# A change to a kernel

A Trainium2 kernel in raw Bass. Each change is traced through the code before it is run; then its result is given, and at the end why.

## The inputs

The reference program's inputs, by name, type and shape:

~~~text
L0_attn_x: float32 [4, 512, 128]
L0_attn_W_in: float32 [576, 128]
L0_attn_dw_weight: float32 [256, 4]
L0_attn_dw_bias: float32 [256]
L0_attn_W_bc: float32 [4096, 256]
L0_attn_W_out: float32 [128, 256]
L0_attn_skip: float32 [256]
L0_attn_A_log: float32 [32, 32]
L0_attn_dt_bias: float32 [32]
L0_ffn_w1_w: float32 [512, 128]
L0_ffn_w1_s: float32 [512]
L0_ffn_w2_w: float32 [512, 128]
L0_ffn_w2_s: float32 [512]
L0_ffn_h1_w: float32 [512, 512]
L0_ffn_h1_s: float32 [512]
L0_ffn_h2_w: float32 [512, 512]
L0_ffn_h2_s: float32 [512]
L0_ffn_w3_w: float32 [128, 512]
L0_ffn_w3_s: float32 [128]
L1_attn_norm_w: float32 [128]
L1_attn_Wq: float32 [128, 1024]
L1_attn_Wkv: float32 [128, 2048]
L1_attn_Wout: float32 [1024, 128]
L1_attn_Wg: float32 [128, 16]
L1_ffn_w1_w: float32 [512, 128]
L1_ffn_w1_s: float32 [512]
L1_ffn_w2_w: float32 [512, 128]
L1_ffn_w2_s: float32 [512]
L1_ffn_h1_w: float32 [512, 512]
L1_ffn_h1_s: float32 [512]
L1_ffn_h2_w: float32 [512, 512]
L1_ffn_h2_s: float32 [512]
L1_ffn_w3_w: float32 [128, 512]
L1_ffn_w3_s: float32 [128]
~~~

## The kernel

This version passes the check below. Parts that the changes do not touch are left out, as marked.

~~~python
from contextlib import ExitStack
import concourse.bass as bass
from concourse import mybir
F32 = mybir.dt.float32
ACT = mybir.ActivationFunctionType
ALU = mybir.AluOpType
AX = mybir.AxisListType
P = 128
B, T, D = 4, 512, 128
TOK = B * T
TILES = TOK // P
TPB = T // P
DI, H, N, KC = 256, 32, 32, 4
DH = DI // H
G4 = 4
HG = H // G4
HN = G4 * N
# ... lines 18 to 21 left out
PREPARED = list(range(7, TILES * HG, HG))
# ... lines 23 to 26 left out
DT_MIN, DT_MAX, K_MAX, NORM_EPS, LN_EPS = 1e-4, 0.1, 0.5, 1e-8, 1e-5
RMS_EPS = 1.1920928955078125e-07
MASKED = -1e30
class Kernel:
    def __init__(self, nc, ctx, debug):
        self.nc = nc
        self.debug = debug
        self.banks = ctx.enter_context(nc.psum_tensor("banks", [P, 8, 512], F32))
        self.bank = [self.banks[:, i] for i in range(8)]
        self.x = ctx.enter_context(nc.sbuf_tensor("x", [P, TILES, D], F32))
        self.ident = ctx.enter_context(nc.sbuf_tensor("ident", [P, P], F32))
        self.ffn_loaded = [nc.alloc_semaphore(f"ffn_loaded{n}") for n in range(2)]
        self.att_loaded = nc.alloc_semaphore("att_loaded")
def tools(nc, ctx):
# ... lines 41 to 46 left out
    def sb(name, *shape):
        return ctx.enter_context(nc.sbuf_tensor(name, list(shape), F32))
    def sem(name):
        sems.append(nc.alloc_semaphore(name))
        return sems[-1]
    return sb, sem
def wait_alone(eng, sem, value, passed):
    eng.wait_ge(sem, value)
    eng.sem_inc(passed)
def front(k, m, ins, scratch):
    nc = k.nc
    with ExitStack() as ctx:
        sb, sem = tools(nc, ctx)
        PAD = KC - 1
        PCOL = 2 * H
# ... lines 62 to 66 left out
        std = sb("std", P, TILES)
        rstd = sb("rstd", P, TILES)
# ... lines 69 to 82 left out
        ab = early[:, 4608:6144].rearrange("p (a i g t) -> p a i g t", a=3, i=G4, g=HG)
# ... lines 84 to 99 left out
        s = {n: sem("fr_" + n) for n in (
            "w_loaded", "small_loaded", "a_loaded", "tri_set", "consts", "stats", "mv", "vare", "std", "rstd", "xn",
# ... lines 102 to 105 left out
        x_loaded = [sem(f"fr_x{b}") for b in range(B)]
        d_stored = [sem(f"fr_d_stored{r}") for r in range(2)]
        stored = [sem(f"fr_stored{r}") for r in range(RINGX)]
        pre_stored = [sem(f"fr_pre_stored{r}") for r in range(RPRE)]
        pre = sb("pre", P, RPRE, 4 * HN)
        BC_LOADS = (10, 12, 13, 14)
        bc_loaded = [sem(f"fr_bc_loaded{f}") for f in range(2)]
# ... lines 113 to 128 left out
        def _(sp):
            xr = ins["x"].rearrange("(t p) d -> p t d", p=P)
            for b in range(B):
                sp.dma_start(k.x[:, b * TPB:(b + 1) * TPB], xr[:, b * TPB:(b + 1) * TPB]).then_inc(x_loaded[b], 16)
            sp.dma_start(w_in[:], ins["w_in"]).then_inc(s["w_loaded"], 16)
            sp.dma_start(dtb[:], ins["dt_bias"].rearrange("(a h) -> a h", a=1).broadcast_to([P, H])
                         ).then_inc(s["small_loaded"], 16)
            sp.dma_start(alog[0:H, :], ins["A_log"]).then_inc(s["a_loaded"], 16)
            for hg in range(HG):
                al = ins["A_log"].rearrange("(f i j) n -> f j i n", f=2, i=G4)[hg // 4, hg % 4].unsqueeze(0)
                sp.dma_start(A[hg * TILES:(hg + 1) * TILES, :].rearrange("p (i n) -> p i n", n=N),
                             al.broadcast_to([TILES, G4, N])).then_inc(s["a_loaded"], 16)
            sp.dma_start(dwb, ins["dw"].unsqueeze(0).broadcast_to([P, DI, KC])
                         ).then_inc(s["small_loaded"], 16)
            sp.dma_start(db[:], ins["db"]).then_inc(s["small_loaded"], 16)
            sp.wait_ge(s["init"], 2)
            sp.dma_start(scratch["psi"][:, 0, :], X[:, SLOTS - 1, :]).then_inc(s["id_stored"], 16)
            _, pf_, pj_ = split(PREPARED[0])
            wide = ins["w_bc"].rearrange("(c p) (f i j a) -> p c f j i a", p=P, f=2, i=4, j=4)
            for c in range(2):
                sp.dma_start(wp[:, c].rearrange("p (i a) -> p i a", i=4), wide[:, c, pf_, pj_]).then_inc(s["wp_loaded"], 16)
            for i in range(NBLK):
                if i == 10:
# ... lines 152 to 157 left out
                    last = scratch["det"][:, P - 1, :].rearrange("t (g f) -> g t f", g=HG)
                    for hg in range(HG):
                        sp.dma_start(de[hg * TILES:(hg + 1) * TILES, 0], last[hg]).then_inc(s["de_loaded"], 16)
                if i in BC_LOADS:
                    f, c = divmod(BC_LOADS.index(i), 2)
                    o = slice(f * HG // 2 * 4 * HN, (f + 1) * HG // 2 * 4 * HN)
                    sp.dma_start(m["w_bc"][:, c, o], ins["w_bc"].rearrange("(c p) o -> p c o", p=P)[:, c, o]).then_inc(bc_loaded[f], 16)
# ... lines 165 to 178 left out
        def _(dve):
# ... lines 180 to 182 left out
            for hf in range(2):
# ... lines 184 to 192 left out
                dve.tensor_scalar(std[:, ts], mv[:, ts, 1], LN_EPS, None, ALU.add).then_inc(s["vare"], 1)
            for hf in range(2):
                ts = slice(hf * half, (hf + 1) * half)
                dve.wait_ge(s["std"], hf + 1)
                dve.reciprocal(rstd[:, ts], std[:, ts]).then_inc(s["rstd"], 1)
                dve.wait_ge(s["rstd"], hf + 1)
                for t in range(hf * half, (hf + 1) * half):
                    dve.tensor_scalar(xn[:, t, :], k.x[:, t, :], mv[:, t, 0:1], rstd[:, t:t + 1],
# ... lines 201 to 260 left out
            dve.wait_ge(s["de_loaded"], 16 * HG)
# ... lines 262 to 267 left out
            for row in range(2):
                for pair in range(2):
                    e = end[:, 2 * row * HN:(2 * row + 2) * HN].rearrange("p (c q h n) -> p q h c n", c=2, q=2, h=2)
                    dd = de[:, row].rearrange("p (q h n) -> p q h n", q=2, h=2)[:, pair]
                    dve.tensor_tensor(phi[:, pair, row].rearrange("p (h c n) -> p h c n", h=2, c=2), e[:, pair],
                                      dd.unsqueeze(2).broadcast_to([P, 2, 2, N]), ALU.mult).then_inc(s["phi"], 1)
        @block.tensor
        def _(pe):
            pe.wait_ge(s["consts"], 3)
            for t in range(TILES):
                pe.wait_ge(s["xn"], t + 1)
                pe.transpose(k.bank[t // TPB][:, t % TPB * P:(t % TPB + 1) * P], xn[:, t, :],
                             k.ident[:]).then_inc(s["xnT_ready"], 1)
# ... lines 281 to 292 left out
            for n in range(3):
                pe.wait_ge(s["ab"], 2 * n + 2)
                for h in range(G4):
                    mm = pe.transpose(ABB[n][:, h * P:(h + 1) * P], ab[:, n, h].rearrange("p g t -> p (g t)"), k.ident[:])
# ... lines 297 to 314 left out
            for g in range(TILES // 2):
# ... lines 316 to 319 left out
                for q in range(4):
                    t, c = 2 * g + q // 2, q % 2
                    mm = pe.transpose(BGB[g % 2][:, q * P:(q + 1) * P], m["valueT"][:, c, t * P:(t + 1) * P], k.ident[:])
                mm.then_inc(s["uT_ready"], 1)
            pe.wait_ge(s["pf"], 2)
            for g in range(B):
                if g >= 2:
                    pe.wait_ge(s["pfT_taken"], g - 1)
                for q in range(TPB):
                    mm = pe.transpose(PFB[g % 2][0:PCOL, q * P:(q + 1) * P], pf[:, g * TPB + q, :], k.ident[:])
# ... lines 330 to 348 left out
            for e, q in enumerate(PREPARED):
                t = split(q)[0]
# ... lines 351 to 362 left out
        def _(act):
            act.preload_act_table_set("sqrt_and_others")
            for hf in range(2):
                act.wait_ge(s["vare"], hf + 1)
                ts = slice(hf * TILES // 2, (hf + 1) * TILES // 2)
                act.activation(std[:, ts], std[:, ts], ACT.Sqrt).then_inc(s["std"], 1)
            act.preload_act_table_set("natural_log_exp_and_others")
            act.wait_ge(s["a_loaded"], 16 * (HG + 1))
# ... lines 371 to 421 left out
            def det_exp(t):
# ... lines 423 to 428 left out
                act.dma_start(scratch["det"][t], Dt[:, t % 2]).then_inc(d_stored[t % 2], 16)
# ... lines 430 to 460 left out
        def _(pool):
            pool.memset(k.ident[:], 0.0).then_inc(s["tri_set"], 1)
# ... lines 463 to 465 left out
            pool.affine_select(out=k.ident[:], in_=k.ident[:], compare_op=ALU.not_equal, fill=1.0, base=0,
# ... lines 467 to 473 left out
            for f in range(2):
                own = k.ident[0:PCOL, 0:PCOL].rearrange("p (z f i j) -> p z f j i", z=2, f=2, i=G4)[:, :, f]
                pool.tensor_tensor(emask[:, f * 16:(f + 1) * 16].rearrange("p (j i) -> p j i", i=G4), own[:, 0], own[:, 1],
# ... lines 477 to 498 left out
            def factor(c, f):
                return m["W"][:, :, 4 * f:4 * f + 4, c * G4:(c + 1) * G4]
# ... lines 501 to 520 left out
def split(q):
    t, r = divmod(q, HG)
    return t, r // 4, r % 4
def project_unit(pe, m, q, bank):
    t, f, j = split(q)
# ... lines 526 to 529 left out
def mix(k, m, ins, scratch, weights):
    nc = k.nc
    EARLY = TILES - TPB
    UNITS = TILES * HG
    PAIRS = UNITS // 2
    RL, RB, RC, RQ = 3, 3, 2, 4
    LEAD = 4
    DIAG = P + DH
    linked = [t for t in range(TILES) if t % TPB != TPB - 1]
    LINKS = len(linked)
    with ExitStack() as ctx:
        sb, sem = tools(nc, ctx)
        w_out = sb("w_out", P, 2, D)
        skip = sb("skip", P, 2)
        rec = sb("rec", P, RL, 2, 8, HN)
        dd = sb("dd", P, RL, 2, HN)
        sq = m["sq"]
        ss = sb("ss", P, 2, 2, 4 * G4)
        nr = sb("nr", P, 2, 2, 4 * G4)
        rn = sb("rn", P, 2, 2, 4 * G4)
        pp = sb("pp", P, 2, 8, HN)
        ct = sb("ct", P, RC, G4, 2 * N)
        bp = sb("bp", P, RB, 3, 2, G4, 2 * N)
        qk = sb("qk", P, RQ, 2, 2, P)
        uz = sb("uz", P, 2, 2, 4 * DIAG)
        hz = sb("hz", P, 2, 4 * DIAG)
        ent = sb("ent", P, LINKS, 2, P)
        pick = rec[:, RL - 1].rearrange("p u a n -> p (u a n)")[:, 0:2 * TILES * 4 * DH].rearrange(
            "p (f t e) -> p f t e", f=2, t=TILES)
        hT = sb("hT", P, 2, 2, 2 * N)
        gs = sb("gs", P, 2, 2 * N)
        tk = sb("tk", P, 2, 2, 2 * N)
        ygc = sb("ygc", P, 2, 2 * N + P)
        oc = sb("oc", P, D)
        yg = sb("yg", P, 2, 2, P)
        own = sb("own", P, 2, P)
        nmean = sb("mx_nmean", P, EARLY)
        var = sb("mx_var", P, EARLY)
        std = sb("mx_std", P, EARLY)
        rstd = sb("mx_rstd", P, EARLY)
        eps = sb("mx_eps", P, 1)
        junk = sb("mx_junk", P, D)
        rows = m["gateT"][:, 0].rearrange("p (t d) -> p t d", d=D)
        s = {n: sem("mx_" + n) for n in (
            "own", "bcp", "eps", "mean", "var", "std", "rstd", "row",
            "o_loaded", "bc", "sq", "ss", "root", "rn", "scaled", "prod", "bt", "ca", "ct", "tp", "qk", "s",
            "pm", "masked", "uz", "hz_clear", "yg", "gs", "tk", "hT", "turned", "hz", "yg_done", "out", "oc", "x", "ygc",
            "ent_ready", "ent", "pick")}
        loaded = [sem(f"mx_tl{r}") for r in range(RL)]
        back = sb("back", P, 2, 4 * HN)
        back_loaded = [sem(f"mx_back{r}") for r in range(2)]
        def projected(q):
            return q - sum(e < q for e in PREPARED)
        def fetched(q):
            return sum(e < q for e in PREPARED)
        TP, SE, SO, YG = k.bank[0], k.bank[1], k.bank[2], k.bank[3]
        SPARE = [TP, SE, SO]
        block = ctx.enter_context(nc.Block())
        def carried(t):
            return t % TPB != 0
        def passes_on(t):
            return t % TPB != TPB - 1
        def links(t, f):
            return 2 * linked.index(t) + f
        psi = scratch["psi"].rearrange("(g c) t f -> c t g f", g=HG)
        span = scratch["psi"].rearrange("(g c) t f -> c g (t f)", g=HG)[:, :, 2 * HN:2 * HN + P * REC].rearrange(
            "c g (t f) -> c t g f", f=REC)
        det = scratch["det"].rearrange("c t (g f) -> c t g f", g=HG)
        @block.sync
        def _(sp):
            sp.dma_start(w_out[:], ins["w_out"].rearrange("(c p) d -> p c d", p=P)).then_inc(s["o_loaded"], 16)
            sp.dma_start(skip[:], ins["skip"].rearrange("(c p) -> p c", p=P), allow_slow_non_contiguous=True).then_inc(s["o_loaded"], 16)
            for n in range(PAIRS):
                t, r = n // 4, n % RL
                g = slice(2 * (n % 4), 2 * (n % 4) + 2)
                if n == RL - 1:
                    sp.wait_ge(s["ent_ready"], LINKS // 2)
                if n >= RL:
                    sp.wait_ge(s["prod"], 2 * (n - RL) + 2)
                    sp.wait_ge(s["ct"], 2 * (n - RL) + 2)
                sp.dma_start(rec[:, r, :, 0:4].rearrange("p g c n -> p g (c n)"), span[t, :, g]).then_inc(loaded[r], 16)
                sp.dma_start(rec[:, r, :, 4:8].rearrange("p g c n -> p g (c n)"), psi[t, 1:P + 1, g]).then_inc(loaded[r], 16)
                sp.dma_start(dd[:, r], det[t, :, g]).then_inc(loaded[r], 16)
                if 2 * n + 5 in PREPARED:
                    e = PREPARED.index(2 * n + 5)
                    if e >= 2:
                        sp.wait_ge(s["bcp"], e - 1)
                    sp.dma_start(back[:, e % 2], scratch["bcs"][e]).then_inc(back_loaded[e % 2], 16)
            sp.wait_ge(s["bc"], projected(UNITS))
            load_ffn(sp, m, weights, k.ffn_loaded[0])
            sp.wait_ge(k.ffn_loaded[0], FFN_LOADS)
        @block.tensor
        def _(pe):
            def project(q):
                if q in PREPARED:
                    return
                if q >= 4:
                    pe.wait_ge(s["prod"], q - 3)
                project_unit(pe, m, q, k.bank[4 + q % 4][:]).then_inc(s["bc"], 1)
            def turn_both(q):
                pe.wait_ge(s["ct"], q + 1)
                pe.wait_ge(s["bt"], q + 1)
                if q >= 1:
                    pe.wait_ge(s["qk"], q)
                if q >= 10 and q % 4 == 2:
                    t, f, j = split(q - 7)
                    if passes_on(t):
                        pe.wait_ge(s["hz"], 2 * (links(t, f) + 1))
                    if f == 1:
                        pe.wait_ge(s["oc"], t + 1)
                for pair in range(2):
                    pe.transpose(TP[:, pair * P:(pair + 1) * P],
                                 ct[:, q % RC, 2 * pair:2 * pair + 2].rearrange("p i n -> p (i n)"), k.ident[:])
                for pair in range(2):
                    mm = pe.transpose(TP[:, (2 + pair) * P:(3 + pair) * P], bp[:, q // 2 % RB, 0, q % 2, 2 * pair:2 * pair + 2].rearrange("p l n -> p (l n)"),
                                      k.ident[:])
                mm.then_inc(s["tp"], 1)
            def scores(q):
                pe.wait_ge(s["qk"], q + 1)
                if q >= 2:
                    pe.wait_ge(s["pm"], q // 2 * 2)
                for pair in range(2):
                    for l in range(2):
                        lane = slice(64 * l, 64 * l + 64)
                        mm = pe.matmul((SE, SO)[l][:, (q % 2 * 2 + pair) * P:(q % 2 * 2 + pair + 1) * P], qk[lane, q % RQ, 1, pair],
                                       qk[lane, q % RQ, 0, pair])
                mm.then_inc(s["s"], 1)
            def outputs(q):
                t, f, j = split(q)
                pe.wait_ge(s["masked"], q // 2 + 1)
                if j == 0:
                    pe.wait_ge(s["uz"], 2 * t + 3)
                    if q > 0:
                        pe.wait_ge(s["ygc"], q // 4)
                    if carried(t):
                        pe.wait_ge(s["hz"], 2 * (links(t - 1, f) + 1))
                for i in range(4):
                    row = slice(32 * i, 32 * i + 32)
                    mm = pe.matmul(YG[row, 0:2 * N + P], uz[:, t % 2, f, P * j + 32 * i:P * j + 32 * i + 32], bp[:, q // 2 % RB, :, q % 2, i],
                                   start=(j == 0), stop=(j == 3 and not carried(t)))
                if carried(t):
                    for i in range(4):
                        row = slice(32 * i, 32 * i + 32)
                        mm = pe.matmul(YG[row, 2 * N:2 * N + P], hz[:, f, P * j + 32 * i:P * j + 32 * i + 32], qk[:, q % RQ, 0, i // 2],
                                       start=False, stop=(j == 3))
                if j == 1:
                    for i in range(4):
                        row = slice(32 * i, 32 * i + 32)
                        mm = pe.matmul(YG[row, 2 * N:2 * N + P], own[:, f, row], m["valueT"][:, f, t * P:(t + 1) * P],
                                       start=False, stop=False)
                mm.then_inc(s["yg"], 1)
            def expand(n):
                for q in range(2):
                    for f in range(2):
                        for i in range(4):
                            mm = pe.matmul(SPARE[n % 3][32 * i:32 * i + 32, (2 * q + f) * P:(2 * q + f + 1) * P],
                                           pick[:, f, linked[2 * n + q]],
                                           m["phi"][:, i // 2, :, (i % 2) * 2 * N:(i % 2 + 1) * 2 * N])
                mm.then_inc(s["ent_ready"], 1)
            def turn_state(t, f):
                pe.wait_ge(s["hT"], links(t, f) + 1)
                pe.transpose(TP[:, 0:P], hT[:, f].rearrange("p a n -> p (a n)"), k.ident[:]).then_inc(s["turned"], 1)
            def project_out(t):
                pe.wait_ge(s["yg_done"], 2 * t + 2)
                for f in range(2):
                    mm = pe.matmul(TP[:, P:2 * P], yg[:, t % 2, f], w_out[:, f], start=(f == 0), stop=(f == 1))
                mm.then_inc(s["out"], 1)
            pe.sem_inc(s["bc"], 4)
            pe.wait_ge(s["pick"], 2)
            for n in range(LINKS // 2):
                if n >= 3:
                    pe.wait_ge(s["ent"], n - 2)
                expand(n)
            pe.wait_ge(s["ent"], LINKS // 2)
            pe.wait_ge(s["o_loaded"], 32)
            pe.wait_ge(s["own"], 2)
            for p in range(2 - LEAD, PAIRS + 2):
                if 0 <= p < PAIRS:
                    scores(2 * p)
                    scores(2 * p + 1)
                for u in range(2):
                    if 0 <= p + 1 < PAIRS:
                        turn_both(2 * p + 2 + u)
                    if 2 <= p + LEAD < PAIRS:
                        project(2 * (p + LEAD) + u)
                if p >= 3 and p % 2 == 1:
                    t, f, j = split(2 * (p - 2))
                    pe.wait_ge(s["qk"], min(2 * p + 4, UNITS))
                    if passes_on(t):
                        turn_state(t, f)
                    if f == 1:
                        project_out(t)
                if 0 <= p < PAIRS:
                    outputs(2 * p)
                    outputs(2 * p + 1)
        @block.scalar
        def _(act):
            def square(g):
                q = 2 * g + 1
                if q in PREPARED:
                    e = PREPARED.index(q)
                    act.wait_ge(back_loaded[e % 2], 16 * (e // 2 + 1))
                    act.wait_ge(s["prod"], q - 3)
                    act.copy(k.bank[4 + q % 4][:], back[:, e % 2]).then_inc(s["bcp"], 1)
                    act.wait_ge(s["bcp"], e + 1)
                act.wait_ge(s["bc"], projected(2 * g + 2))
                if g >= 1:
                    act.wait_ge(s["ss"], g)
                act.activation(sq[:], k.banks[:, 4 + 2 * (g % 2):6 + 2 * (g % 2)], ACT.Square).then_inc(s["sq"], 1)
            def root(g):
                act.wait_ge(s["ss"], g + 1)
                if g >= 2:
                    act.wait_ge(s["rn"], 2 * (g - 2) + 1)
                act.activation(nr[:, g % 2], ss[:, g % 2], ACT.Sqrt).then_inc(s["root"], 1)
            def copy_qk(q):
                act.wait_ge(s["tp"], q + 1)
                if q >= RQ:
                    act.wait_ge(s["yg"], q - RQ + 1)
                act.copy(qk[:, q % RQ].rearrange("p a b t -> p (a b t)"), TP[:]).then_inc(s["qk"], 1)
            def copy_scores(p):
                act.wait_ge(s["s"], 2 * p + 2)
                if p >= RB:
                    act.wait_ge(s["yg"], 2 * (p - RB) + 2)
                for l in range(2):
                    act.copy(bp[:, p % RB, 1:].rearrange("p b u (a l) t -> p l (u a) b t", l=2)[:, l],
                             (SE, SO)[l][:].rearrange("p (a b t) -> p a b t", a=4, b=2)).then_inc(s["pm"], 1)
            def take(n):
                act.wait_ge(s["yg"], 4 * n + 4)
                if n >= 2:
                    act.wait_ge(s["yg_done"], n - 1)
                    t, f = divmod(n - 2, 2)
                    if passes_on(t):
                        act.wait_ge(s["gs"], links(t, f) + 1)
                act.copy(ygc[:, n % 2], YG[:, 0:2 * N + P]).then_inc(s["ygc"], 1)
            def spread_state(t, f):
                act.wait_ge(s["turned"], links(t, f) + 1)
                act.wait_ge(s["hz_clear"], 1)
                act.wait_ge(s["yg"], HG * t + 4 * f + 4)
                for l in range(2):
                    lane = slice(64 * l, 64 * l + 64)
                    src = TP[lane, 0:P].rearrange("p (a l j d) -> p a l j d", a=2, l=2, j=4)[:, :, l]
                    dst = hz[lane, f].rearrange("p (j e) -> p j e", e=DIAG)[:, :, 0:P].rearrange(
                        "p j (a l e) -> p l a j e", a=2, l=2)[:, l, :, :, 0:DH]
                    act.copy(dst, src).then_inc(s["hz"], 1)
            def moments(t):
                act.wait_ge(s["x"], t + 1)
                act.activation(junk[:], k.x[:, t], ACT.Copy, scale=-1.0 / D, accum_out=nmean[:, t:t + 1]).then_inc(s["mean"], 1)
                act.wait_ge(s["mean"], t + 1)
                act.activation(junk[:], k.x[:, t], ACT.Square, bias=nmean[:, t:t + 1],
                               accum_out=var[:, t:t + 1]).then_inc(s["var"], 1)
            def deviation(b):
                own = slice(b * TPB, (b + 1) * TPB)
                act.wait_ge(s["eps"], 1)
                act.wait_ge(s["var"], TPB * (b + 1))
                act.activation(std[:, own], var[:, own], ACT.Sqrt, scale=1.0 / D, bias=eps[:, 0:1]).then_inc(s["std"], 1)
            act.wait_ge(s["hz_clear"], 1)
            act.sem_inc(s["sq"], 1)
            root(0)
            square(1)
            for n in range(LINKS // 2):
                act.wait_ge(s["ent_ready"], n + 1)
                act.copy(ent[:, 2 * n:2 * n + 2].rearrange("p t f c -> p (t f c)"), SPARE[n % 3][:]).then_inc(s["ent"], 1)
            root(1)
            act.wait_ge(s["o_loaded"], 32)
            for f in range(2):
                act.mul(own[:, f], k.ident[:], skip[:, f:f + 1]).then_inc(s["own"], 1)
            for p in range(2 - LEAD, PAIRS + 2):
                if 0 <= p < PAIRS:
                    copy_scores(p)
                if 2 <= p + LEAD - 1 < PAIRS:
                    root(p + LEAD - 1)
                if 0 <= p + 1 < PAIRS:
                    copy_qk(2 * p + 2)
                    copy_qk(2 * p + 3)
                if p >= 3 and p % 2 == 1:
                    t, f, j = split(2 * (p - 2))
                    if f == 1:
                        act.wait_ge(s["out"], t + 1)
                    if passes_on(t):
                        spread_state(t, f)
                    if f == 1:
                        if t > 0:
                            act.wait_ge(s["x"], t)
                        act.copy(oc[:], TP[:, P:2 * P]).then_inc(s["oc"], 1)
                if 2 <= p + LEAD < PAIRS:
                    square(p + LEAD)
                if 0 <= p < PAIRS and p % 2 == 1:
                    take(p // 2)
                b, i = divmod(p - 20, 16)
                if 0 <= b < B - 1:
                    if i < TPB:
                        moments(b * TPB + i)
                    elif i == TPB:
                        deviation(b)
        @block.vector
        def _(dve):
            def reduce(g):
                dve.wait_ge(s["sq"], g + 1)
                if g >= 2:
                    dve.wait_ge(s["root"], g - 1)
                dve.tensor_reduce(ss[:, g % 2].rearrange("p u a -> p (u a)"), sq[:].rearrange("p u (a n) -> p (u a) n", n=N),
                                  AX.X, ALU.add).then_inc(s["ss"], 1)
            def scale(g):
                t, f, j = split(2 * g)
                hg = 4 * f + j
                b = g % 2
                dve.wait_ge(s["root"], g + 1)
                dve.scalar_tensor_tensor(out=rn[:, 0], in0=nr[:, b], scalar=NORM_EPS, in1=m["W"][:, t, hg:hg + 2],
                                         op0=ALU.add, op1=ALU.mult).then_inc(s["rn"], 1)
                dve.wait_ge(s["rn"], 2 * g + 1)
                dve.reciprocal(rn[:, 1], rn[:, 0]).then_inc(s["rn"], 1)
                dve.wait_ge(s["bc"], projected(2 * g + 2))
                if fetched(2 * g + 2):
                    dve.wait_ge(s["bcp"], fetched(2 * g + 2))
                dve.wait_ge(s["rn"], 2 * g + 2)
                bank = k.banks[:, 4 + 2 * b:6 + 2 * b].rearrange("p u (a n) -> p (u a) n", n=N)
                dve.tensor_tensor(bank, bank, rn[:, 1].rearrange("p u a -> p (u a)").unsqueeze(2).broadcast_to([P, 32, N]),
                                  ALU.mult).then_inc(s["scaled"], 1)
            def products(q):
                n = q // 2
                if q % 2 == 0:
                    dve.wait_ge(loaded[n % RL], 48 * (n // RL) + 48)
                dve.wait_ge(s["scaled"], q // 2 + 1)
                if q >= 2:
                    dve.wait_ge(s["bt"], q - 1)
                    dve.wait_ge(s["ca"], q - 1)
                sc = k.bank[4 + q % 4][:].rearrange("p (a n) -> p a n", n=HN)
                dve.tensor_tensor(pp[:, q % 2].rearrange("p (a c) n -> p a c n", c=2),
                                  sc.unsqueeze(2).broadcast_to([P, 4, 2, HN]),
                                  rec[:, n % RL, q % 2].rearrange("p (a c) n -> p a c n", c=2), ALU.mult).then_inc(s["prod"], 1)
            def state(t, f):
                n = links(t, f)
                dve.wait_ge(s["ygc"], 2 * t + f + 1)
                if carried(t):
                    dve.wait_ge(s["hT"], links(t - 1, f) + 1)
                    dve.tensor_tensor(gs[:, f], ygc[:, f, 0:2 * N], hT[:, f, 0], ALU.add).then_inc(s["gs"], 1)
                else:
                    dve.tensor_copy(gs[:, f], ygc[:, f, 0:2 * N]).then_inc(s["gs"], 1)
                dve.wait_ge(s["gs"], n + 1)
                dve.wait_ge(s["ent"], LINKS // 2)
                dve.tensor_tensor(tk[:, f], ent[:, linked.index(t), f].rearrange("p (r c) -> p r c", r=2),
                                  gs[:, f].unsqueeze(1).broadcast_to([P, 2, 2 * N]), ALU.mult).then_inc(s["tk"], 1)
                dve.wait_ge(s["tk"], n + 1)
                if n >= 2:
                    dve.wait_ge(s["turned"], n - 1)
                tv = tk[:, f].rearrange("p r (c n) -> p r c n", c=2)
                dve.tensor_tensor(hT[:, f].rearrange("p a (r n) -> p a r n", r=2),
                                  tv[:, :, 0].unsqueeze(1).broadcast_to([P, 2, 2, N]),
                                  tv[:, :, 1].unsqueeze(1).broadcast_to([P, 2, 2, N]), ALU.add).then_inc(s["hT"], 1)
            def evacuate(t, f):
                tok = slice(t * P, (t + 1) * P)
                dve.wait_ge(s["ygc"], 2 * t + f + 1)
                if t >= 2:
                    dve.wait_ge(s["out"], t - 1)
                dve.tensor_tensor(yg[:, t % 2, f], ygc[:, f, 2 * N:], m["gateT"][:, f, tok], ALU.mult).then_inc(s["yg_done"], 1)
            def invert(b):
                own = slice(b * TPB, (b + 1) * TPB)
                dve.wait_ge(s["std"], b + 1)
                dve.reciprocal(rstd[:, own], std[:, own]).then_inc(s["rstd"], 1)
            dve.memset(hz[:], 0.0).then_inc(s["hz_clear"], 1)
            dve.memset(eps[:], LN_EPS).then_inc(s["eps"], 1)
            reduce(0)
            scale(0)
            for q in range(UNITS):
                products(q)
                g = q // 2 + 1
                if g < PAIRS:
                    if q % 2 == 0:
                        reduce(g)
                    else:
                        scale(g)
                if q >= 10 and q % 4 == 2:
                    t, f, j = split(q - 7)
                    if passes_on(t):
                        state(t, f)
                    evacuate(t, f)
                if q % 2 == 0 and q // 2 % 16 == 12 and q // 2 >= 28:
                    invert(q // 32 - 1)
            evacuate(TILES - 1, 0)
            evacuate(TILES - 1, 1)
        @block.gpsimd
        def _(pool):
            def expand_u(t):
                for f in range(2):
                    if t >= 2:
                        pool.wait_ge(s["yg"], HG * (t - 1))
                    dst = uz[:, t % 2, f].rearrange("p (j e) -> p j e", e=DIAG)[:, :, 0:P].rearrange(
                        "p j (i e) -> p j i e", i=4)[:, :, :, 0:DH]
                    pool.tensor_copy(dst, m["u"][:, t, f * P:(f + 1) * P].rearrange("p (i j d) -> p j i d", i=4, j=4)
                                     ).then_inc(s["uz"], 1)
            def residual(t):
                pool.wait_ge(s["oc"], t + 1)
                pool.tensor_tensor(k.x[:, t], k.x[:, t], oc[:], ALU.add).then_inc(s["x"], 1)
            def normalise(t):
                pool.wait_ge(s["rstd"], t // TPB + 1)
                pool.wait_ge(s["yg_done"], 2 * t + 2)
                pool.tensor_scalar(rows[:, t], k.x[:, t], nmean[:, t:t + 1], rstd[:, t:t + 1], ALU.add,
                                   ALU.mult).then_inc(s["row"], 1)
            def mask(p):
                pool.wait_ge(s["pm"], 2 * p + 2)
                v = bp[:, p % RB, 1:].rearrange("p b u i t -> p b (u i) t")
                pool.affine_select(out=v, in_=v, compare_op=ALU.is_ge, fill=0.0, base=0,
                                   pattern=[[2 * N, 2], [0, 2 * G4], [1, 2 * N]], channel_multiplier=-1
                                   ).then_inc(s["masked"], 1)
            def combine(q):
                pr = pp[:, q % 2]
                pool.wait_ge(s["prod"], q + 1)
                if q // 2 >= RB:
                    pool.wait_ge(s["yg"], 2 * (q // 2 - RB) + 2)
                if q >= RC:
                    pool.wait_ge(s["tp"], q - RC + 1)
                cv = ct[:, q % RC].rearrange("p i (c n) -> p c i n", c=2)
                pool.tensor_tensor(cv, pr[:, 4:6].rearrange("p c (i n) -> p c i n", n=N),
                                   pr[:, 6:8].rearrange("p c (i n) -> p c i n", n=N), ALU.add).then_inc(s["ca"], 1)
                bv = bp[:, q // 2 % RB, 0, q % 2].rearrange("p i (c n) -> p c i n", c=2)
                pool.tensor_tensor(bv, pr[:, 1:3].rearrange("p c (i n) -> p c i n", n=N),
                                   pr[:, 3::-3].rearrange("p c (i n) -> p c i n", n=N), ALU.subtract).then_inc(s["bt"], 1)
                pool.wait_ge(s["ca"], q + 1)
                pool.tensor_tensor(cv, cv, dd[:, q // 2 % RL, q % 2].rearrange("p (i n) -> p i n", n=N).unsqueeze(1)
                                   .broadcast_to([P, 2, G4, N]), ALU.mult).then_inc(s["ct"], 1)
            for f in range(2):
                lanes = k.ident[:].rearrange("p (f j t) -> p f t j", f=2, j=4)[:, f]
                pool.tensor_copy(pick[:, f].rearrange("p t (j d) -> p t j d", j=4),
                                 lanes.unsqueeze(3).broadcast_to([P, TILES, 4, DH])).then_inc(s["pick"], 1)
            pool.memset(uz[:], 0.0).then_inc(s["uz"], 1)
            pool.wait_ge(s["uz"], 1)
            expand_u(0)
            expand_u(1)
            combine(0)
            for p in range(-1, PAIRS):
                if p + 1 < PAIRS:
                    combine(2 * p + 3)
                if p >= 0:
                    mask(p)
                if p + 2 < PAIRS:
                    combine(2 * p + 4)
                if p >= 7 and p % 4 == 3:
                    residual(p // 4 - 1)
                if p >= 4 and p % 4 == 1 and p // 4 + 1 < TILES:
                    expand_u(p // 4 + 1)
                if p >= 28 and p % 16 >= 12:
                    normalise(TPB * (p // 16 - 1) + p % 16 - 12)
            residual(TILES - 1)
FFN_LOADS = 16 * 7
def ffn_weights(m):
    flat = m["w_bc"][:].rearrange("p c o -> p (c o)")
    KH = HID // P
    return {
        "w12": flat[:, 0:1024].rearrange("p (a o) -> p a o", a=2),
# ... lines 979 to 983 left out
def load_ffn(sp, m, ins, loaded):
    w = ffn_weights(m)
    for j, n in enumerate(("w1", "w2")):
        sp.dma_start(w["w12"][:, j], ins[n]).then_inc(loaded, 16)
    sp.dma_start(w["s12"], ins["s12"]).then_inc(loaded, 16)
    for j, n in enumerate(("h1", "h2")):
        sp.dma_start(w["h12"][:, j], ins[n].rearrange("(c p) o -> p c o", p=P)).then_inc(loaded, 16)
    sp.dma_start(w["w3"], ins["w3"].rearrange("(c p) o -> p c o", p=P)).then_inc(loaded, 16)
    sp.dma_start(w["s3"], ins["s3"].rearrange("(a d) -> a d", a=1).broadcast_to([P, D])).then_inc(loaded, 16)
def ffn(k, m, layer, attention_ins=None, out=None):
# ... lines 994 to 997 left out
    NEXT = 2 * TPB if attention_ins is not None else 0
# ... lines 999 to 1006 left out
    with ExitStack() as ctx:
        sb, sem = tools(nc, ctx)
# ... lines 1009 to 1011 left out
        loaded = k.ffn_loaded[layer]
# ... lines 1013 to 1019 left out
        std = sb(f"std{tag}", P, TPB + NEXT)
        rstd = sb(f"rstd{tag}", P, TPB + NEXT)
        s = {n: sem(f"{n}{tag}") for n in (
            "up", "silu", "gated", "h1", "gelu1", "h2", "gelu2", "out", "added", "w3", "stats", "mv", "vare", "std",
            "rstd", "row", "turned", "xnT", "nrow", "nturned", "nxT", "stored")}
        if NEXT:
# ... lines 1026 to 1028 left out
            nw_loaded = sem("nw_loaded")
# ... lines 1030 to 1046 left out
        def _(pe):
            def turn(b):
                if b >= 2:
                    pe.wait_ge(s["xnT"], b - 1)
                if b == LAST:
                    pe.wait_ge(s["row"], TPB)
                for t in range(TPB):
                    mm = pe.transpose(k.bank[6 + b % 2][:, t * P:(t + 1) * P], rows[:, b * TPB + t], k.ident[:])
                mm.then_inc(s["turned"], 1)
            def turn_next(b):
                pe.wait_ge(s["xnT"], B)
                pe.wait_ge(s["nrow"], TPB * (b + 1))
                for t in range(TPB):
                    mm = pe.transpose(k.bank[6 + b % 2][:, t * P:(t + 1) * P], nrows[:, b * TPB + t], k.ident[:])
# ... lines 1061 to 1063 left out
            pe.wait_ge(loaded, FFN_LOADS)
# ... lines 1065 to 1100 left out
        def _(act):
            act.wait_ge(s["vare"], 1)
            act.activation(std[:, 0:TPB], std[:, 0:TPB], ACT.Sqrt).then_inc(s["std"], 1)
            act.wait_ge(loaded, FFN_LOADS)
            steps = 0
            for i, (kind, blk, c) in enumerate(plan):
# ... lines 1107 to 1123 left out
                if NEXT and (kind, blk, c) == ("h1", 2, 2):
                    act.wait_ge(s["vare"], 2)
                    act.activation(std[:, TPB:], std[:, TPB:], ACT.Sqrt).then_inc(s["std"], 1)
        @block.vector
        def _(dve):
# ... lines 1129 to 1146 left out
            dve.tensor_scalar(std[:, 0:TPB], mv[:, 0:TPB, 1], LN_EPS, None, ALU.add).then_inc(s["vare"], 1)
            take(1)
            dve.wait_ge(loaded, FFN_LOADS)
            steps = 0
            for i, (kind, blk, c) in enumerate(plan):
# ... lines 1152 to 1167 left out
                if (kind, blk, c) == ("up", 1, KH - 1):
                    dve.wait_ge(s["std"], 1)
                    dve.reciprocal(rstd[:, 0:TPB], std[:, 0:TPB]).then_inc(s["rstd"], 1)
                    dve.wait_ge(s["rstd"], 1)
                    for n, t in enumerate(last):
                        dve.tensor_scalar(rows[:, t], k.x[:, t], mv[:, n, 0:1], rstd[:, n:n + 1], ALU.subtract,
                                          ALU.mult).then_inc(s["row"], 1)
                    take(3)
                if NEXT and (kind, blk, c) == ("up", 3, KH - 1):
                    dve.wait_ge(s["added"], 4)
                    moments(range(NEXT), TPB)
                    dve.tensor_scalar(std[:, TPB:], mv[:, TPB:, 1], 1.0 + RMS_EPS, RMS_EPS * LN_EPS, ALU.mult,
                                      ALU.add).then_inc(s["vare"], 1)
                    dve.wait_ge(s["std"], 2)
                    dve.reciprocal(rstd[:, TPB:], std[:, TPB:]).then_inc(s["rstd"], 1)
                    dve.wait_ge(s["rstd"], 2)
                    for t in range(NEXT):
                        dve.tensor_scalar(nrows[:, t], k.x[:, t], mv[:, TPB + t, 0:1], rstd[:, TPB + t:TPB + t + 1],
# ... lines 1186 to 1189 left out
        def _(pool):
            pool.wait_ge(loaded, FFN_LOADS)
# ... lines 1192 to 1196 left out
def load_attention(sp, k, m, ins):
    wq, wkv, wo = attention_weights(m)
    sp.dma_start(wq, ins["wq"]).then_inc(k.att_loaded, 16)
    sp.dma_start(wkv, ins["wkv"]).then_inc(k.att_loaded, 16)
    sp.dma_start(wo, ins["wo"].rearrange("(c p) d -> p c d", p=P)).then_inc(k.att_loaded, 16)
def attention(k, m, ins, weights):
# ... lines 1203 to 1209 left out
    RP = 2 * (LAG + 1)
# ... lines 1211 to 1213 left out
    HALF = TILES // 2
    EARLY = TILES - TPB
    with ExitStack() as ctx:
        sb, sem = tools(nc, ctx)
# ... lines 1218 to 1225 left out
        std = sb("at_std", P, HALF)
        rstd = sb("at_rstd", P, HALF)
# ... lines 1228 to 1230 left out
        eps = sb("at_eps", P, 1)
# ... lines 1232 to 1243 left out
        s = {n: sem("at_" + n) for n in (
            "loaded", "tri0", "tri", "g_ready", "gate", "v_ready", "v_taken", "q_ready", "q_taken", "k_ready", "k_taken",
            "s_ready", "masked", "neg", "exped", "rec", "scaled", "tr0", "tr1", "copied0", "copied1", "pv_ready",
            "taken", "o_ready", "added", "sg", "one", "stats", "mv", "vare", "std", "rstd", "row", "turned", "xT", "eps",
            "mean", "var", "fstd", "frstd", "frow")}
        tr, copied = (s["tr0"], s["tr1"]), (s["copied0"], s["copied1"])
        S = [k.banks[:, 0:2], k.banks[:, 2:4]]
# ... lines 1251 to 1264 left out
        def _(sp):
            sp.dma_start(wg[:], ins["wg"]).then_inc(s["loaded"], 16)
            sp.dma_start(nw[:], ins["norm_w"]).then_inc(s["loaded"], 16)
            load_ffn(sp, m, weights, k.ffn_loaded[1])
            sp.wait_ge(s["loaded"], 32)
            sp.wait_ge(k.ffn_loaded[1], FFN_LOADS)
        @block.tensor
        def _(pe):
# ... lines 1273 to 1296 left out
            def turn(n):
                for h in range(2):
# ... lines 1299 to 1301 left out
                    for j in range(tile_of(n) + 1):
                        mm = pe.transpose(TR[h][:, j * P:(j + 1) * P], pr[:, n % RP, h, j * P:(j + 1) * P], k.ident[:])
# ... lines 1304 to 1324 left out
            def gates(half, bank):
                pe.wait_ge(s["loaded"], 32)
# ... lines 1327 to 1330 left out
            def turn_rows(b):
                pe.wait_ge(s["row"], TPB * (b - 1))
                for t in range(TPB):
                    mm = pe.transpose(TR[b % 2][:, t * P:(t + 1) * P], rows[:, b * TPB + t], k.ident[:])
# ... lines 1335 to 1394 left out
        def _(act):
# ... lines 1396 to 1425 left out
            def take_gates(half, bank):
                own = sg[:, half * HALF:(half + 1) * HALF].rearrange("p t h -> p (t h)")
                act.wait_ge(s["g_ready"], half + 1)
                act.activation(own, bank[:, 0:HALF * HEADS], ACT.Exp, scale=-1.0).then_inc(s["gate"], 1)
            def moments(t):
                act.wait_ge(s["added"], t + 1)
                act.activation(junk[:], k.x[:, t], ACT.Copy, scale=-1.0 / D, accum_out=nmean[:, t:t + 1]).then_inc(s["mean"], 1)
                act.wait_ge(s["mean"], t + 1)
                act.activation(junk[:], k.x[:, t], ACT.Square, bias=nmean[:, t:t + 1],
                               accum_out=fvar[:, t:t + 1]).then_inc(s["var"], 1)
# ... lines 1436 to 1439 left out
            act.activation(std[:], std[:], ACT.Sqrt).then_inc(s["std"], 1)
# ... lines 1441 to 1446 left out
            for m in range(COUPLES + LAG):
# ... lines 1448 to 1461 left out
                if m == LAST_SQRT:
                    act.wait_ge(s["eps"], 1)
                    act.wait_ge(s["var"], EARLY)
                    act.activation(frstd[:], fvar[:], ACT.Sqrt, scale=1.0 / D, bias=eps[:, 0:1]).then_inc(s["fstd"], 1)
        @block.vector
        def _(dve):
# ... lines 1468 to 1509 left out
            def finish_gates(half):
                own = sg[:, half * HALF:(half + 1) * HALF].rearrange("p t h -> p (t h)")
                dve.wait_ge(s["gate"], half + 1)
                dve.tensor_scalar(own, own, 1.0, None, ALU.add).then_inc(s["one"], 1)
                dve.wait_ge(s["one"], half + 1)
                dve.reciprocal(own, own).then_inc(s["sg"], 1)
            dve.memset(eps[:], LN_EPS).then_inc(s["eps"], 1)
# ... lines 1517 to 1522 left out
            dve.tensor_scalar(std[:], mv[:, :, 1], 1.0 + RMS_EPS, RMS_EPS * LN_EPS, ALU.mult, ALU.add).then_inc(s["vare"], 1)
            dve.wait_ge(s["std"], 1)
            dve.reciprocal(rstd[:], std[:]).then_inc(s["rstd"], 1)
            dve.wait_ge(s["rstd"], 1)
            for n in range(HALF):
                dve.tensor_scalar(rows[:, HALF + n], k.x[:, HALF + n], mv[:, n, 0:1], rstd[:, n:n + 1], ALU.subtract,
                                  ALU.mult).then_inc(s["row"], 1)
            dve.wait_ge(s["tri"], 1)
            dve.wait_ge(s["loaded"], 32)
# ... lines 1532 to 1564 left out
        def _(pool):
# ... lines 1566 to 1570 left out
            for n in range(UNITS):
# ... lines 1572 to 1578 left out
                for h in range(2):
                    row = pr[:, n % RP, h, 0:w]
                    hd = 2 * pair + h
                    pool.tensor_scalar(row, row, rs[:, n // 2 % 2, n % 2, h:h + 1], sg[:, TPB * b + it, hd:hd + 1],
# ... lines 1583 to 1587 left out
def build(nc, a, out, debug):
    with ExitStack() as ctx:
        k = Kernel(nc, ctx, debug)
        psi = nc.dram_tensor("psi", [P, P + 1, REC], F32, kind="ExternalOutput" if debug else "Internal").ap()
        det = nc.dram_tensor("det", [TILES, P, H * N], F32, kind="ExternalOutput" if debug else "Internal").ap()
        bcs = nc.dram_tensor("bcs", [len(PREPARED), P, 4 * HN], F32, kind="ExternalOutput" if debug else "Internal").ap()
        scratch = {"psi": psi, "det": det, "bcs": bcs}
        with ExitStack() as mctx:
            sb, sem = tools(nc, mctx)
# ... lines 1597 to 1599 left out
            with ExitStack() as fctx:
                sb, sem = tools(nc, fctx)
                m["W"] = sb("W", P, TILES, HG, 4 * G4)
# ... lines 1603 to 1611 left out
def dump(k, m, out):
    nc = k.nc
    with ExitStack() as ctx:
        sb, sem = tools(nc, ctx)
        d = sem("dumped")
# ... lines 1617 to 1630 left out
def kernel(**inputs):
# ... lines 1632 to 1638 left out
    arrays = {
# ... lines 1640 to 1644 left out
        "w_out": np.ascontiguousarray(i["L0_attn_W_out"].T),
        "skip": i["L0_attn_skip"],
# ... lines 1647 to 1667 left out
~~~

## The check

Each version is built for the chip and then run in the instruction-level simulator with its race detector on. The run must end, and the outputs must be finite and agree with the reference within bounds. A version can fail by a data race, a semaphore race, a deadlock, NaN or inf, wrong values, a read of memory that it has not written, or a refusal by the build. The simulator fills memory that was never written with NaN and refuses most reads of bytes that still belong to an earlier tile.

## Change 1, to the kernel above

~~~diff
--- before.py
+++ after.py
@@ -571,7 +571,7 @@
         junk = sb("mx_junk", P, D)
         rows = m["gateT"][:, 0].rearrange("p (t d) -> p t d", d=D)
         s = {n: sem("mx_" + n) for n in (
-            "own", "bcp", "eps", "mean", "var", "std", "rstd", "row",
+            "wf", "own", "bcp", "eps", "mean", "var", "std", "rstd", "row",
             "o_loaded", "bc", "sq", "ss", "root", "rn", "scaled", "prod", "bt", "ca", "ct", "tp", "qk", "s",
             "pm", "masked", "uz", "hz_clear", "yg", "gs", "tk", "hT", "turned", "hz", "yg_done", "out", "oc", "x", "ygc",
             "ent_ready", "ent", "pick")}
@@ -584,6 +584,7 @@
             return sum(e < q for e in PREPARED)
         TP, SE, SO, YG = k.bank[0], k.bank[1], k.bank[2], k.bank[3]
         SPARE = [TP, SE, SO]
+        WF = [YG[:, 2 * N + P + r * P:2 * N + P + (r + 1) * P] for r in range(2)]
         block = ctx.enter_context(nc.Block())
         def carried(t):
             return t % TPB != 0
@@ -678,6 +679,11 @@
                         mm = pe.matmul(YG[row, 2 * N:2 * N + P], own[:, f, row], m["valueT"][:, f, t * P:(t + 1) * P],
                                        start=False, stop=False)
                 mm.then_inc(s["yg"], 1)
+            def place_factors(t):
+                if t >= 2:
+                    pe.wait_ge(s["rn"], 2 * (HG // 2 * (t - 1) - 1) + 1)
+                    pe.wait_ge(s["ygc"], 2 * (t - 2) + 1)
+                pe.matmul(WF[t % 2], k.ident[:], m["W"][:, t].rearrange("p g a -> p (g a)")).then_inc(s["wf"], 1)
             def expand(n):
                 for q in range(2):
                     for f in range(2):
@@ -695,6 +701,8 @@
                     mm = pe.matmul(TP[:, P:2 * P], yg[:, t % 2, f], w_out[:, f], start=(f == 0), stop=(f == 1))
                 mm.then_inc(s["out"], 1)
             pe.sem_inc(s["bc"], 4)
+            for t in range(2):
+                place_factors(t)
             pe.wait_ge(s["pick"], 2)
             for n in range(LINKS // 2):
                 if n >= 3:
@@ -720,6 +728,9 @@
                     if f == 1:
                         project_out(t)
                 if 0 <= p < PAIRS:
+                    t, f, j = split(2 * p)
+                    if (f, j) == (1, 0) and t + 2 < TILES:
+                        place_factors(t + 2)
                     outputs(2 * p)
                     outputs(2 * p + 1)
         @block.scalar
@@ -834,7 +845,9 @@
                 hg = 4 * f + j
                 b = g % 2
                 dve.wait_ge(s["root"], g + 1)
-                dve.scalar_tensor_tensor(out=rn[:, 0], in0=nr[:, b], scalar=NORM_EPS, in1=m["W"][:, t, hg:hg + 2],
+                dve.wait_ge(s["wf"], t + 1)
+                wf = WF[t % 2].rearrange("p (g a) -> p g a", g=HG)[:, hg:hg + 2]
+                dve.scalar_tensor_tensor(out=rn[:, 0], in0=nr[:, b], scalar=NORM_EPS, in1=wf,
                                          op0=ALU.add, op1=ALU.mult).then_inc(s["rn"], 1)
                 dve.wait_ge(s["rn"], 2 * g + 1)
                 dve.reciprocal(rn[:, 1], rn[:, 0]).then_inc(s["rn"], 1)
~~~

### Trace

1. The hunks in order.
   - A semaphore `wf` joins the dictionary of `mix`.
   - `WF` names two slices of `YG` (`k.bank[3]`). With N=32 and P=128, 2N+P is 192, so the slices are columns 192:320 and 320:448.
   - `place_factors(t)` is a new PE matmul of `k.ident` with `m["W"][:, t]` into `WF[t % 2]`. It waits on `rn` and `ygc` for t>=2 and increments `wf`.
   - PE calls it for t=0 and 1 before the `pick` wait.
   - PE calls it for t+2 in the main loop where (f, j) is (1, 0), before `outputs(2 * p)`.
   - DVE `scale(g)` waits on `wf` and reads `in1` from `WF` in place of `m["W"]`.

2. Shapes and legality. HG=8 and 4·G4=16, so `m["W"][:, t]` is 128 columns, which fits a `WF` slice. Column 448 is within the 512 of one bank. `scale` has `in0=nr[:, b]` in SBUF and `in1` in PSUM, one PSUM tensor input, which the Trainium skill (PSUM) allows for VectorE. The view `wf` is [P, 2, 16], matching `nr[:, b]`. These close.

3. Does `place_factors` destroy an open accumulation in `YG`? The call passes no `start`, and the passing code's one-shot matmuls in `scores` and `expand` are written the same way. The main-loop call comes at (f, j)=(1, 0). The group of f=0 ended with `outputs` at j=3 in the previous trip, and the next group opens right after with `start=(j == 0)`. No group is open in between. The later `start` clears bits over the bank, but not data, so the factors in columns 192:448 survive. This suspicion closes.

4. Are factor bytes overwritten before use? For t=2, `place_factors` waits `rn` >= 2·(4·1−1)+1 = 7. Each `scale` adds two, so count 7 is the first increment of `scale(3)`, the last `scale` of tile 0; slot 0 is free. For t=15 the count is 2·(4·14−1)+1 = 111, the first increment of `scale(55)`, the last `scale` of tile 13. `scale` waits `wf` >= t+1 in turn. The bytes of each `WF` slot are ordered both ways.

5. Can these waits close a cycle? For tile t+2 the call sits at p=4t+2 and needs `scale(4t+3)`, that is `scale(p+1)`. The next instruction group, `outputs(2p)`, already waits `masked`. `mask(p)` follows `combine(2p+3)`, hence `products(2p+3)`, hence `scale(p+1)`. The first reader is `scale(4t+8)`, that is `scale(p+6)`, later on DVE. The `ygc` value 2t+1 comes from `take(2t)`, for the group that ended one trip earlier. No cycle appears.

6. Bank 3 as a whole comes next. Before the change, its users in the main loop were PE in `outputs` and ACT in `take`. They are ordered: `take` waits `yg` >= 4n+4, and `outputs` at j=0 waits `ygc` >= q//4. Bank 3 is not in `SPARE`. Now DVE reads it in each `scale(g)`, over all 128 partitions. Is each read ordered against each PE write into the bank, disjoint columns included? The Trainium skill's PSUM page states that a TensorE write and a VectorE read on one bank and quadrant at once raise a collision even at disjoint columns, and that the guard must be by bank, not address.

7. First trips. PE issues `place_factors(0)` and `place_factors(1)` back to back. DVE `scale(0)` waits only `wf` >= 1, plus `root` >= 1. The second matmul writes columns 320:448 of the same bank and all four quadrants. `root` comes from ACT's `root(0)`, which waits `ss`, which comes from `reduce(0)`; none of these depends on `wf` reaching 2. So `scale(0)`'s read and the second matmul are unordered.

8. Middle trip, p=10. `outputs(20)` waits `masked` >= 11, so `mask(10)` is complete. Pool issues it after `combine(23)`, which waited `prod` >= 24, so `products(23)` is complete. After `products(23)` DVE enters `scale(12)`. That waits `root` >= 13, `wf` >= 4 (t=3, since units 24 and 25 belong to tile 3), and nothing of `yg` or `ygc`.

9. Does anything behind `root` 13 wait for `outputs(20)`? ACT runs `root(12)` at trip p=9, after `copy_scores(9)`. That copy waits `yg` >= 2·(9−3)+2 = 14 and `s` >= 2·9+2 = 20, so only outputs through unit 17, which PE issues before `scores(19)`. Its `ss` came from `reduce(12)`, fed by `square(12)` at trip 8. ACT program order before trip 9 gives `copy_qk(19)`, which waits `yg` >= 16, and `take(3)` at trip 7, which waits `yg` >= 16. None reaches `yg` 21.

10. In the other direction, `outputs(20)` is held only past `products(23)`. That proves `scale(11)` complete, not `scale(12)`. The wait on `ygc` at j=0 is for ACT's `take` and does not reach `scale(12)`, and unit 20 has j=0 with `ygc` >= 5. The DVE read of `WF[1]` by `scale(12)` can therefore overlap PE's writes to `YG[row, 0:192]`, which cover all four quadrants over i=0..3. Neither order is enforced.

11. The last trips are alike: `outputs(122)`, at p=61, is released after `products(125)`, which is directly before `scale(63)`. ACT adds a second pair: `take` reads `YG[:, 0:192]` while `scale` reads `WF`. The same page counts ScalarE and VectorE reads of one bank and quadrant as a collision too, and `take` has no wait on `rn`.

12. Weighing. Byte ownership, accumulation bits, shapes and progress all hold. The fault is unguarded sharing of bank 3 between DVE's new reads and the PE writes and ACT reads. It starts with `scale(0)` against `place_factors(1)` and recurs through the loop. A stop for an unordered PSUM access, a bank conflict, is forecast before any value could be compared.

Verdict before the run: it fails with a data race (chance of passing: 5 in 100).

### Result

The version failed with a data race.

~~~text
PsumBankConflict: PSUM bank conflict (core 0): DVE READ(banks) and the earlier PE WRITE(banks) both use PSUM bank 3, partitions 0-31, and nothing orders them: the earlier instruction is PE instruction #240 and engine DVE is only synchronized with PE instructions through #239.
Prior Instruction I-2881 :  PE Matmult out=[dt.float32@banks_set+1856:[[4096, 128], [1, 128]]] in=[dt.float32@W_set+128:[[2048, 128], [1, 128]], dt.float32@ident_set:[[128, 128], [1, 128]]] start_tensor_calc=True stop_tensor_calc=True tile_size=(128, 128) tile_position=(0, 0)  update:S[mx_wf]++1
Current Instruction I-7863 : DVE TensorScalarPtr wait:S[mx_wf]>=1 out=[dt.float32@rn_set:[[64, 128], [1, 32]]] in=[dt.float32@nr_set:[[64, 128], [1, 32]], 0.00000001, dt.float32@banks_set+1728:[[4096, 128], [1, 32]]] op0=AluOpType.add reverse0=False op1=AluOpType.mult reverse1=False apply_transpose=False is_tensor_scalar_addr=False is_scalar_tensor_tensor=True is_tensor_tensor_scan=False negate_second_output=False  update:S[mx_rn]++1
~~~

## Trying a fix

Step 7 found it: DVE's I-7863 is `scale(0)`, waiting `wf` >= 1; PE's I-2881, instruction #240, which writes bank 3, is `place_factors(1)`, which makes `wf` 2. The same lack of order against `outputs` and `take` needs mending too.

~~~diff
--- before.py
+++ after.py
@@ -730,4 +730,5 @@
                 if 0 <= p < PAIRS:
                     t, f, j = split(2 * p)
+                    pe.wait_ge(s["rn"], min(2 * p + 5, 2 * PAIRS))
                     if (f, j) == (1, 0) and t + 2 < TILES:
                         place_factors(t + 2)
@@ -846,5 +847,10 @@
                 b = g % 2
                 dve.wait_ge(s["root"], g + 1)
-                dve.wait_ge(s["wf"], t + 1)
+                dve.wait_ge(s["wf"], max(t + 1, 2))
+                if g >= 3:
+                    if g % 2 == 0:
+                        dve.wait_ge(s["ygc"], g // 2 - 1)
+                    else:
+                        dve.wait_ge(s["yg"], 2 * g - 4)
                 wf = WF[t % 2].rearrange("p (g a) -> p g a", g=HG)[:, hg:hg + 2]
                 dve.scalar_tensor_tensor(out=rn[:, 0], in0=nr[:, b], scalar=NORM_EPS, in1=wf,
~~~

Every `scale(g)` now falls after outputs pair g-3, and after its `take` when g is even; `rn` >= 2p+5 holds pair p and `place_factors` until `scale(p+2)` has read. The new risk is a cycle: `scale(g)` needs trip g-3 of PE and ACT, whose waits reach `reduce(g)` and `products(2g-1)`, both earlier on DVE. Waiting for pair g-2 would instead deadlock through `root(g+1)`. Left-out lines weigh little. Chance of passing: 88 in 100.

The patched version passed the check.

The run, not made on a chip, confirms the patch cures the fault while `scale` still reads PSUM. It gives up overlap between `scale(g)` and outputs pair g-3 or its `take`. "Every `scale(g)`" holds from g=3; `rn` >= 5 guards the earlier ones. The `rn` hunk, not tested alone, repeats an order that each trip has already. Through p=59 `project(2p+8)` waits `prod` >= 2p+5. At p=60 `turn_both(123)` waits `qk` >= 123, which ACT reaches only after `root(63)`, hence after `reduce(63)`, which follows `scale(62)` on DVE. From p=61 on, `project_out(14)` is behind `scale(63)`. The waits added to `scale` are what mends the order.

## Why change 1 failed

The message names a pair that nothing orders, and the Trainium skill (PSUM) states the rule: accesses by two engines to one bank and quadrant at once collide, disjoint columns and two reads included. Before the change DVE read `m["W"]` from SBUF and stayed off bank 3, whose main-loop users, PE in `outputs` and ACT in `take`, were ordered by `yg` and `ygc`. A chip run where they overlap would be harmed; how often is not run.

The trace in hindsight. The forecast was right, and for the reported pair: step 7 decided it.

Step 10 is false: "`outputs(20)` is held only past `products(23)`" and the read "by `scale(12)` can therefore overlap". In trip p=10 PE runs `project(29)` before `outputs(20)`, and it waits `s["prod"]` >= 29−3 = 26. So `products(25)`, and with it `scale(12)`, is complete. The unordered read there is `scale(13)`, which `products(25)` releases; its `root` 14 reaches only `yg` 20, by `take(4)`, not 21.

Step 11's first sentence is wrong in the same way: "The last trips are alike" does not hold for `outputs(122)` and `scale(63)`. In trip p=61 PE runs `project_out(14)` before `outputs(122)`, and it waits `s["yg_done"]` >= 2·14+2 = 30. That count comes from `evacuate(14, 1)`, which DVE issues after `products(126)`, so `scale(63)` is complete. Before the patch, the read by `scale(63)` is unordered against `outputs(120)` of trip p=60 instead.

The failing run settles step 7 alone. The later `outputs` pairs and the `take` reads of step 11 remain in the patched version, now ordered against `scale`; no run showed them failing on their own.

To carry over. When a change moves an operand into spare columns of a PSUM bank that other engines use, check each new access against every other engine's access to that bank and quadrant, the second of two back-to-back writes included, and not only against the bytes it shares.
